# A change to a kernel

A Trainium2 kernel in raw Bass. Each change is traced through the code before it is run; then its result is given, and at the end why.

## The inputs

From the reference program:

~~~python
kernel_name = 'mk_adj_resnorm_d4_adj_r2_a3e782'
~~~

The reference program's inputs, by name, type and shape:

~~~text
x: float32 [64, 128, 128]
adj: float32 [128, 128]
L0_gnn_W1: float32 [256, 128]
L0_gnn_b1: float32 [256]
L0_gnn_g1: float32 [256]
L0_gnn_be1: float32 [256]
L0_gnn_W2: float32 [128, 256]
L0_gnn_b2: float32 [128]
L0_gnn_g2: float32 [128]
L0_gnn_be2: float32 [128]
L1_gnn_W1: float32 [128, 128]
L1_gnn_b1: float32 [128]
L1_gnn_W2: float32 [128, 128]
L1_gnn_b2: float32 [128]
L2_gnn_W_lin: float32 [128, 128]
L2_gnn_W_val: float32 [128, 128]
L2_gnn_a: float32 [4, 32]
L2_gnn_W_out: float32 [128, 128]
L2_gnn_src: int32 [256]
L2_gnn_dst: int32 [256]
L3_gnn_Wg0: float32 [128, 128]
L3_gnn_bg0: float32 [128]
L3_gnn_Wg1: float32 [128, 128]
L3_gnn_bg1: float32 [128]
L3_gnn_Wih: float32 [4, 512, 128]
L3_gnn_Whh: float32 [4, 512, 128]
L3_gnn_bih: float32 [4, 512]
L3_gnn_bhh: float32 [4, 512]
~~~

## The kernel

This version passes the check below. Parts that the changes do not touch are left out, as marked.

~~~python
from contextlib import ExitStack
import numpy as np
import concourse.bass as bass
from concourse import mybir
from concourse.alu_op_type import AluOpType as ALU
FP = mybir.dt.float32
ACT = mybir.ActivationFunctionType
AX = mybir.AxisListType
B, N, D = 64, 128, 128
HID = 256
E = 256
HEADS = 4
DH = D // HEADS
SKIPS = 4
TPG = 4
GW = TPG * D
G = B // TPG
NC0 = HID // 128
EPS = 1e-5
SLOPE = 0.2
COLS = ["b1a", "b1b", "g1a", "g1b", "be1a", "be1b", "b2", "g2", "be2", "l1b1", "l1b2", "bg0", "bg1", "att"]
COL = {name: k for k, name in enumerate(COLS)}
BIH = len(COLS)
BHH = BIH + 4 * SKIPS
NCOL = BHH + 4 * SKIPS
MATS = ["w1a", "w1b", "w2a", "w2b", "l1w1", "l1w2", "wlin", "wval", "wout", "wg0", "wg1"]
MAT = {name: k * 128 for k, name in enumerate(MATS)}
PROBES = 15
PASSES = 3
MID = N // 2
ROUNDS = 2
LEVELS = 7
NUDGE = 1e-10
WY_GAP0 = range(0, 4)
WY_C = {0: 4, 3: 5, 6: 6, 9: 7, 12: 8}
WY_GAP1 = range(9, 12)
WY_D = {0: 12, 3: 13, 6: 14, 9: 15}
assert N == 2 ** LEVELS
CUT = 16
DEFLATE = 2.0 * np.sqrt(2.0) / (8.0 * 2.0 ** -24)
TINY = 1e-30
FAR = 1e30
SMALL, HUGE = 1e-15, 1e15
COUNTED = B // TPG
RUN = 8
RUNS = N // RUN
SETS = [slice(0, B // 2), slice(B // 2, B * 3 // 4), slice(B * 3 // 4, B)]
FIRST, REST = slice(0, B * 3 // 4), slice(B * 3 // 4, B)
L1, L2A, L2B, L3A = 0, G, 2 * G, 3 * G
END = 4 * G + 5
HALF = G // 2
UNIT_B = {1: 4, 2: 8, 3: 8, 4: 8}
BLOCK = 2 * UNIT_B[4] // TPG
UNIT_PAIRS = B // UNIT_B[4] // 2
GATE_FN = [ACT.Sigmoid, ACT.Sigmoid, ACT.Tanh, ACT.Sigmoid]
def build(nc, x, adj, adj_t, cols, mats, wih, whh, edges, out):
    ctx = ExitStack()
    with ctx:
        def sb(name, *shape, dt=FP):
            return ctx.enter_context(nc.sbuf_tensor(name, [N, *shape], dt))
        def sem(name):
            return ctx.enter_context(nc.semaphore(name))
        bank = [ctx.enter_context(nc.psum_tensor(f"bank{k}", [128, 512], FP)) for k in range(8)]
        X = sb("X", B * D)
        H = sb("H", NC0 * B * N)
        V2 = H[:, 0:B * D]
        HT = H[:, B * D:2 * B * D]
        OT = sb("OT", B * N)
# ... lines 69 to 76 left out
        ident = identw[:, 1:N + 1]
# ... lines 78 to 82 left out
        edge_idx = sb("edge_idx", E)
        head_mask = sb("head_mask", HEADS)
        sm = sb("sm", 64)
        AhT = sb("AhT", N)
        RT = sb("RT", 2, N + 1)
        A, unit_cols, XC = RT[:, 0, 0:N], RT[:, 1, 0:N], RT[:, 1, N:N + 1]
        QT = sb("QT", N)
        VB = sb("VB", N)
        VR = [sb(f"VR{h}", N) for h in range(2)]
# ... lines 92 to 95 left out
        WB = sb("WB", N)
# ... lines 97 to 106 left out
        hot = sb("hot", N)
        zup = sb("zup", N)
        Z = sb("Z", N)
        gam = sb("gam", N)
        sg = sb("sg", 96)
        ZT = sb("ZT", N)
        U = sb("U", N)
        UT = sb("UT", N)
        buf = [[sb(f"buf{k}{h}", GW) for h in range(2)] for k in range(3)]
        feed = [sb(f"feed{h}", GW) for h in range(2)]
        wide = [sb(f"wide{h}", 2 * GW) for h in range(2)]
# ... lines 118 to 122 left out
        XY = [buf[1][h][:, 0:2 * N] for h in range(2)]
# ... lines 124 to 144 left out
        both = sb("both", E)
        srcT = sb("srcT", 2, N)
        log_adj = sb("log_adj", E)
        same_f = sb("same_f", E)
        same_b = sb("same_b", E)
        far_f = sb("far_f", E)
        far_b = sb("far_b", E)
        a_blk = sb("a_blk", HEADS)
        le, pr, scf, scb = [OT[:, k * 2 * E:(k + 1) * 2 * E].rearrange("p (c e) -> p c e", c=2) for k in range(4)]
        attn = OT[:, 10 * E:12 * E].rearrange("p (c e) -> p c e", c=2)
        qs = [OT[:, 12 * E + h * GW:12 * E + (h + 1) * GW] for h in range(2)]
        wide2 = [OT[:, 16 * E + h * 2 * GW:16 * E + (h + 1) * 2 * GW] for h in range(2)]
        apad = edge_idx
        bsum = sb("bsum", 4 * SKIPS)
        xs = {w: [[V2[:, (w - 3) * 2048 + (h * w + i) * UNIT_B[w] * (N // w):][:, 0:UNIT_B[w] * (N // w)]
                   for i in range(w)] for h in range(2)] for w in (3, 4)}
        half = sb("half", 2 * UNIT_B[4])
        gate = [OT[:, h * 4 * GW:(h + 1) * 4 * GW].rearrange("p (g c) -> p g c", g=4) for h in range(2)]
        cell = [OT[:, (8 + h) * GW:(9 + h) * GW] for h in range(2)]
# ... lines 164 to 167 left out
        s_mat, s_w, s_edge, s_bis = sem("matrices_in"), sem("lstm_in"), sem("edges_in"), sem("bisected")
# ... lines 169 to 179 left out
        s_ed, s_edp, s_ln = sem("edges_ready"), sem("edges_product"), sem("log_done")
        def stage_sems(prefix, names):
            return {n: sem(f"{prefix}_{n}") for n in names.split()}
        a0 = stage_sems("l0a", "agg agg_copied hid hid_copied centre squared summed step scaled")
        c0 = stage_sems("l0c", "relu mm copied centre squared summed scaled")
        d0 = stage_sems("l0d", "affine tr added")
        f1 = stage_sems("l1", "w_sum w_centred turned turned_copied lin lin_copied ready u normed hid hid_relu val val_copied res added")
        g2 = stage_sems("l2a", "normed tr tr_copied proj q_copied v_copied gath gath_copied lrelu logit")
        x2 = stage_sems("softmax", "padded read exp_in exp attn turned copied")
        h2 = stage_sems("l2b", "vals weighted agg agg_copied res added")
        k3 = stage_sems("l3a", "normed agg agg_copied lin lin_biased lin_relu agg2 agg2_copied lin2 lin2_biased lin2_relu")
        m3 = stage_sems("lstm", "gates ig f gates_read cell tanh_cell h prod xs")
        o3 = stage_sems("out", "tr added stats scaled rstd rstd_step normed_pool normed_act normed_dve")
        wy = stage_sems("wy", "scaled product copied masked")
        block = ctx.enter_context(nc.Block())
        def tile(t, g, k):
            return t[:, bass.ds(g * GW + k * D, D)]
        def group(t, g):
            return t[:, bass.ds(g * GW, GW)]
        def m(name):
            return mat[:, MAT[name]:MAT[name] + 128]
        def c(name):
            return col[:, COL[name]:COL[name] + 1]
        def sc(j):
            return sm[:, j:j + 1]
# ... lines 205 to 207 left out
        def cw(j):
            return colw[:, j:j + 1]
# ... lines 210 to 215 left out
        def win(w, b0, i):
            n = N // w
            return HT.rearrange("p (b t) -> p b t", t=N)[:, bass.ds(b0, UNIT_B[w]), i:i + (n - 1) * w + 1:w]
        def gate_bank(w, h, j):
            if w < SKIPS:
                return bank[4 * (1 - h) + j][:, :]
            return bank[4 + 2 * h + j // 2][:, j % 2 * 256:(j % 2 + 1) * 256]
        def gates_of(i):
            return (0, 2, 3) if i == 0 else (0, 2, 1, 3)
        def out_gate(w, pair, h):
            return gate[h][:, 1 if w == 1 and pair % 2 else 3, :]
        def tanh_of(w, pair, h):
            return hprev[h] if w == 1 and pair % 2 else tcel[h]
        def lin_bank(g):
            return (6, 7, 1, 2, 3, 4, 5)[g % 7]
        def vals_bank(g):
            return 6 if g >= TPG and g % 2 else 2
        def unit(w, pair, i, h):
            return next(f for x, _, _, f in LSTM if x == w) + pair * 2 * w + 2 * i + h
        def copies(w, pair, i, h):
            return (0 if w == 3 else 24) + pair * 2 * w + 2 * i + h
        def cut(t, w):
            n = UNIT_B[w] * (N // w)
            return t[:, 0:n].rearrange("p (b v) -> p b v", b=UNIT_B[w])
        @block.sync
        def _(sp):
            sp.dma_start(adj_sb[:, :], adj).then_inc(s_adj, 16)
            sp.dma_start(adjT_sb[:, :], adj_t).then_inc(s_adj, 16)
            sp.dma_start(col[:, :], cols).then_inc(s_mat, 16)
            sp.dma_start(edge_i[:, :], edges).then_inc(s_edge, 16)
            sp.dma_start(mat[:, :], mats).then_inc(s_mat, 16)
            for k in range(4):
                b0, b1 = k * B // 4, (k + 1) * B // 4
                sp.dma_start(X[:, b0 * D:b1 * D].rearrange("p (b d) -> p b d", d=D),
                             x[b0:b1].rearrange("b n d -> n b d")).then_inc(s_x, 16)
            sp.wait_ge(s_bis, 1)
            sp.dma_start(wih_sb[:, :, :], wih).then_inc(s_w, 16)
            sp.dma_start(whh_sb[:, :, :], whh).then_inc(s_w, 16)
            def store(g):
                sp.dma_start(out[bass.ds(g * TPG, TPG)].rearrange("b n d -> n b d"),
                             group(X, g).rearrange("p (b d) -> p b d", d=D)).then_inc(s_store, 16)
# ... lines 257 to 272 left out
        def _(pool):
# ... lines 274 to 341 left out
            def l0_link(ins):
                l0_steps[0] += 1
                ins.then_inc(a0["step"], 1)
                pool.wait_ge(a0["step"], l0_steps[0])
            def batch_scale(k, width, gamma, beta):
                s1, s2, centre, dev = [tot[:, 2 * j:2 * j + width] for j in range(4)]
                scale, off_ = bnp[:, k:k + width], bnp[:, k + width:k + 2 * width]
                t0, t1 = bnp[:, 8:8 + width], bnp[:, 10:10 + width]
                l0_link(gp.tensor_scalar(s1, s1, 1.0 / (B * N), None, ALU.mult))
                l0_link(gp.tensor_tensor(dev, s1, centre, ALU.add))
                l0_link(gp.tensor_tensor(dev, dev, dev, ALU.mult))
                l0_link(gp.tensor_scalar(s2, s2, 1.0 / (B * N), EPS, ALU.mult, ALU.add))
                l0_link(gp.tensor_tensor(s2, s2, dev, ALU.subtract))
                l0_link(gp.tensor_tensor(t0, s2, half[:, 0:width], ALU.pow))
                l0_link(gp.tensor_tensor(t1, t0, t0, ALU.mult))
                l0_link(gp.tensor_tensor(t1, t1, s2, ALU.mult))
                l0_link(gp.tensor_scalar(t1, t1, -0.5, 1.5, ALU.mult, ALU.add))
                l0_link(gp.tensor_tensor(t0, t0, t1, ALU.mult))
                l0_link(gp.tensor_tensor(scale, gamma, t0, ALU.mult))
                l0_link(gp.tensor_tensor(t1, s1, scale, ALU.mult))
                return gp.tensor_tensor(off_, beta, t1, ALU.subtract)
            pool.wait_ge(s_mat, 2 * 16)
            pool.wait_ge(a0["summed"], 4)
            batch_scale(0, 2, col[:, COL["g1a"]:COL["g1a"] + 2], col[:, COL["be1a"]:COL["be1a"] + 2]
                        ).then_inc(a0["scaled"], 1)
            pool.wait_ge(c0["summed"], 2)
            batch_scale(4, 1, c("g2"), c("be2")).then_inc(c0["scaled"], 1)
            pool.wait_ge(s_bis, 1)
            gp.memset(apad[:, :], 0.0).then_inc(x2["padded"], 1)
            pool.wait_ge(x2["padded"], 1)
            gp.tensor_copy(apad[:, 124:128], a_blk[:, :]).then_inc(x2["padded"], 1)
            done_steps = [0]
            def link(ins):
                done_steps[0] += 1
                ins.then_inc(o3["rstd_step"], 1)
                pool.wait_ge(o3["rstd_step"], done_steps[0])
            def normalise(b):
                gp.tensor_scalar(X[:, b * D:(b + 1) * D], X[:, b * D:(b + 1) * D], mean[:, b:b + 1], rstd[:, b:b + 1],
                                 ALU.subtract, ALU.mult).then_inc(o3["normed_pool"], 1)
            for p in range(UNIT_PAIRS - 1):
                nb = 2 * UNIT_B[4]
                Q = slice(p * nb, (p + 1) * nb)
                me, mo, qe, qo = stx[:, Q, 1], stx[:, Q, 4], stx[:, Q, 2], stx[:, Q, 5]
                pool.wait_ge(o3["stats"], (p + 1) * BLOCK)
                gp.tensor_tensor(lnt[:, 0, Q], me, mo, ALU.subtract).then_inc(o3["rstd_step"], 1)
                gp.tensor_tensor(mean[:, Q], me, mo, ALU.add).then_inc(o3["rstd_step"], 1)
                done_steps[0] += 2
                link(gp.tensor_tensor(lnt[:, 1, Q], qe, qo, ALU.add))
                gp.tensor_tensor(lnt[:, 0, Q], lnt[:, 0, Q], lnt[:, 0, Q], ALU.mult).then_inc(o3["rstd_step"], 1)
                gp.tensor_scalar(mean[:, Q], mean[:, Q], 0.5, None, ALU.mult).then_inc(o3["rstd_step"], 1)
                done_steps[0] += 2
                link(gp.tensor_scalar(lnt[:, 1, Q], lnt[:, 1, Q], 1.0 / D, EPS, ALU.mult, ALU.add))
# ... lines 394 to 405 left out
        CONSTS = 21
        @block.vector
        def _(dve):
# ... lines 409 to 411 left out
            def did(ins):
                n[0] += 1
                ins.then_inc(s_vec, 1)
                return n[0]
            def link(ins):
                dve.wait_ge(s_vec, did(ins))
            def from_pe():
                pes[0] += 1
                dve.wait_ge(s_pe, pes[0])
            def from_sqrt():
                sqs[0] += 1
                dve.wait_ge(s_sqr, sqs[0])
            def from_act():
                acts[0] += 1
                dve.wait_ge(s_act, acts[0])
            def absolute(o, i):
                return v.scalar_tensor_tensor(out=o, in0=i, scalar=-1.0, in1=i, op0=ALU.mult, op1=ALU.max)
            def dot(o, a, b, tmp):
                return v.scalar_tensor_tensor(out=tmp, in0=a, scalar=1.0, in1=b, op0=ALU.mult, op1=ALU.mult,
                                              accum_out=o)
            def axpy(o, a, s, b):
                return v.scalar_tensor_tensor(out=o, in0=a, scalar=s, in1=b, op0=ALU.mult, op1=ALU.add)
# ... lines 434 to 466 left out
            def need(count):
                dve.wait_ge(s_vec, count)
            def finish_norm(Q=slice(0, B)):
                me, mo, qe, qo = stx[:, Q, 1], stx[:, Q, 4], stx[:, Q, 2], stx[:, Q, 5]
                did(v.tensor_tensor(lnt[:, 0, Q], me, mo, ALU.subtract))
                did(v.tensor_tensor(mean[:, Q], me, mo, ALU.add))
                link(v.tensor_tensor(lnt[:, 1, Q], qe, qo, ALU.add))
                did(v.tensor_tensor(lnt[:, 0, Q], lnt[:, 0, Q], lnt[:, 0, Q], ALU.mult))
                did(v.tensor_scalar(mean[:, Q], mean[:, Q], 0.5, None, ALU.mult))
                link(v.tensor_scalar(lnt[:, 1, Q], lnt[:, 1, Q], 1.0 / D, EPS, ALU.mult, ALU.add))
                axpy(lnt[:, 2, Q], lnt[:, 0, Q], 0.25, lnt[:, 1, Q]).then_inc(s_acta, 1)
            def finish_root(Q=slice(0, B)):
                from_act()
                link(v.reciprocal(rstd[:, Q], lnt[:, 3, Q]))
            def normalise(g, signal):
                for k in range(TPG):
                    b = g * TPG + k
                    ins = v.tensor_scalar(tile(X, g, k), tile(X, g, k), mean[:, bass.ds(b, 1)],
                                          rstd[:, bass.ds(b, 1)], ALU.subtract, ALU.mult)
                ins.then_inc(signal, 1)
            seen = [0]
            def row_stats(k=1):
                for b in range(seen[0], min(seen[0] + k, B)):
                    if b % TPG == 0:
                        dve.wait_ge(d0["added"], b // TPG + 1)
                    did(v.bn_stats(stx[:, b, :], X[:, b * D:(b + 1) * D]))
                seen[0] = min(seen[0] + k, B)
            def input_root(Q):
                from_act()
                v.reciprocal(rstd[:, Q], lnt[:, 3, Q]).then_inc(f1["ready"], 1)
            def edges(k):
                if k == 42:
                    dve.wait_ge(f1["w_sum"], 1)
                    axpy(m("l1w1"), bank[5][:, 0:D], -1.0 / D, m("l1w1")).then_inc(f1["w_centred"], 1)
                if k == 2:
                    dve.wait_ge(s_mat, 2 * 16)
                    did(v.tensor_tensor(bsum[:, :], col[:, BIH:BHH], col[:, BHH:NCOL], ALU.add))
                if k == 3:
                    did(v.tensor_scalar(a_blk[:, :], head_mask[:, :], c("att"), None, ALU.mult))
                if k == 4:
                    dve.wait_ge(s_edge, 16)
                    did(v.tensor_copy(ef[:, 0:4], edge_i[:, :]))
                if k == 5:
                    need(n[0])
                    did(v.tensor_scalar(ef[:, 4:5], ef[:, 0:1], float(E), part_idx[:, 0:1], ALU.mult, ALU.add))
                if k == 6:
                    did(v.tensor_scalar(ef[:, 5:6], ef[:, 1:2], float(E), part_idx[:, 0:1], ALU.mult, ALU.add))
                if k == 7:
                    need(n[0])
                    v.tensor_scalar(ef[:, 5:6], ef[:, 5:6], 128.0, None, ALU.add).then_inc(s_ed, 1)
                if k == 11:
                    dve.wait_ge(s_edp, 1)
                    did(v.tensor_copy(key_row, bank[3][:, 0:E]))
                if k == 12:
                    did(v.tensor_copy(b2b[:, :], bank[4][:, 0:D]))
                if k == 13:
                    did(v.tensor_scalar(B0[:, :], bank[4][:, D:2 * D], sc(RS), None, ALU.mult))
                if k == 14:
                    did(v.tensor_scalar(B1T[:, :], bank[4][:, 2 * D:3 * D], c("bg1"), None, ALU.mult))
                if k in (15, 16):
# ... lines 527 to 530 left out
                if k == 17:
                    need(n[0])
                    v.tensor_scalar(perm[:, 0, :], edge_idx[:, :], ef[:, 6:7], None, ALU.is_equal).then_inc(s_ed, 1)
                if k == 18:
                    v.tensor_scalar(perm[:, 1, :], edge_idx[:, :], ef[:, 7:8], None, ALU.is_equal).then_inc(s_ed, 1)
                if k == 23:
                    dve.wait_ge(s_edp, 2)
# ... lines 538 to 567 left out
            for k in range(N - 2):
                J = slice(k + 1, N)
# ... lines 570 to 690 left out
                def chain(ins):
                    count = did(ins)
                    if rnd == ROUNDS - 1:
                        row_stats()
                    need(count)
# ... lines 696 to 711 left out
                def lanes(t, j):
                    return t.rearrange("p d (m j) -> p (d m) j", j=RUN)[:, :, j]
                def both_parts(t):
                    return t.unsqueeze(1).to_broadcast([N, 2, 2 * RUNS])
# ... lines 716 to 871 left out
            def add_and_stats(g, src, ready, signal):
                dve.wait_ge(ready, g + 1)
                v.tensor_tensor(group(X, g), src, group(X, g), ALU.add).then_inc(signal, 1)
                dve.wait_ge(signal, g + 1)
                for k in range(TPG):
                    did(v.bn_stats(stx[:, g * TPG + k, :], tile(X, g, k)))
            def with_row(dst, src, row):
                return v.tensor_tensor(dst.rearrange("p (b d) -> p b d", d=D), src.rearrange("p (b d) -> p b d", d=D),
                                       row[:, :].unsqueeze(1).to_broadcast([N, TPG, D]), ALU.add)
            def norm_sets(t, first):
                for k, at_ in enumerate((HALF, G * 3 // 4, G)):
                    if t == first + at_:
                        need(n[0])
                        finish_norm(SETS[k])
                    if t == first + at_ + 1:
                        finish_root(SETS[k])
            def softmax(part, k):
                if part == 0:
                    dve.wait_ge(s_ln, 1)
                    dve.wait_ge(g2["logit"], (k + 1) * HALF)
                    v.tensor_tensor(le[:, k, :], bank[1][:, 0:E], log_adj[:, :], ALU.add).then_inc(x2["read"], 1)
                    dve.wait_ge(x2["read"], k + 1)
                    did(v.tensor_tensor_scan(scf[:, k, :], far_f[:, :], le[:, k, :], -FAR, ALU.add, ALU.max))
                    link(v.tensor_tensor_scan(scb[:, k, ::-1], far_b[:, ::-1], le[:, k, ::-1], -FAR, ALU.add, ALU.max))
                    link(v.tensor_tensor(scf[:, k, :], scf[:, k, :], scb[:, k, :], ALU.max))
                    v.tensor_tensor(le[:, k, :], le[:, k, :], scf[:, k, :], ALU.subtract).then_inc(x2["exp_in"], 1)
                if part == 1:
                    dve.wait_ge(x2["exp"], k + 1)
                    did(v.tensor_tensor_scan(scf[:, k, :], same_f[:, :], pr[:, k, :], 0.0, ALU.mult, ALU.add))
                    link(v.tensor_tensor_scan(scb[:, k, ::-1], same_b[:, ::-1], pr[:, k, ::-1], 0.0, ALU.mult, ALU.add))
                    link(v.tensor_tensor(scf[:, k, :], scf[:, k, :], scb[:, k, :], ALU.add))
                    did(v.tensor_tensor(scf[:, k, :], scf[:, k, :], pr[:, k, :], ALU.subtract))
                if part == 2:
                    need(n[0])
                    link(v.reciprocal(scb[:, k, :], scf[:, k, :]))
                    v.tensor_tensor(pr[:, k, :], pr[:, k, :], scb[:, k, :], ALU.mult).then_inc(x2["attn"], 1)
                if part == 3:
                    dve.wait_ge(x2["turned"], k + 1)
                    v.tensor_copy(attn[:, :, k * N:(k + 1) * N],
                                  bank[2 if k == 0 else 0][:, 0:E].rearrange("p (c n) -> p c n", c=2)
                                  ).then_inc(x2["copied"], 1)
            for t in range(END):
                norm_sets(t, L1 + 4)
                if t - L1 - 3 in range(G):
                    g = t - L1 - 3
                    dve.wait_ge(f1["val"], g + 1)
                    if g >= 2:
                        dve.wait_ge(f1["res"], g - 1)
                    with_row(buf[2][g % 2][:, :], bank[2][:, :], b2b).then_inc(f1["val_copied"], 1)
                if t - L1 - 4 in range(G):
                    dve.wait_ge(f1["normed"], t - L1 - 3)
                    add_and_stats(t - L1 - 4, bank[3][:, :], f1["res"], f1["added"])
                if t - L2A in range(G):
                    normalise(t - L2A, g2["normed"])
                if t - L2A - 2 in range(G):
                    g = t - L2A - 2
                    dve.wait_ge(g2["proj"], g + 1)
                    if g >= 2:
                        dve.wait_ge(g2["gath"], g - 1)
                    v.tensor_copy(qs[g % 2], bank[5][:, :]).then_inc(g2["q_copied"], 1)
                if t - L2A - 3 in range(G):
                    g = t - L2A - 3
                    dve.wait_ge(g2["gath_copied"], g + 1)
                    v.scalar_tensor_tensor(out=wide[g % 2][:, :], in0=wide[g % 2][:, :], scalar=SLOPE,
                                           in1=wide[g % 2][:, :], op0=ALU.mult, op1=ALU.max).then_inc(g2["lrelu"], 1)
                for k in range(2):
                    softmax(t - (L2A + 4 + HALF * (k + 1)), k)
                norm_sets(t, L2B + 2)
                if t - L2B in range(G):
                    g = t - L2B
                    dve.wait_ge(h2["vals"], g + 1)
                    if g >= 2:
                        dve.wait_ge(h2["agg"], g - 1)
                    if g % HALF == 0:
                        dve.wait_ge(x2["copied"], g // HALF + 1)
                    for k in range(2):
                        ins = v.tensor_tensor(
# ... lines 949 to 968 left out
            def copy_window(w, pair, i, h):
                if w == 3:
                    dve.wait_ge(m3["h"], unit(2, pair, 1, 1) + 1)
                else:
                    dve.wait_ge(m3["h"], unit(3, pair, 2, 1) + 1)
                v.tensor_copy(cut(xs[w][h][i], w), win(w, (pair * 2 + h) * UNIT_B[w], i)).then_inc(m3["xs"], 1)
# ... lines 975 to 987 left out
            def hidden(w, pair, i, h):
                dve.wait_ge(m3["tanh_cell"], unit(w, pair, i, h) + 1)
                dst = cut(hprev[h], w) if i < w - 1 else win(w, (pair * 2 + h) * UNIT_B[w], w - 1)
                v.tensor_tensor(dst, cut(out_gate(w, pair, h), w), cut(tanh_of(w, pair, h), w), ALU.mult).then_inc(m3["h"], 1)
            def residual(g):
                w = slice(g * GW, (g + 1) * GW)
                dve.wait_ge(o3["tr"], g + 1)
                v.tensor_tensor(X[:, w], bank[g % BLOCK][:, :], X[:, w], ALU.add).then_inc(o3["added"], 1)
                dve.wait_ge(o3["added"], g + 1)
            def stats(g, ks):
                for k in ks:
                    b = g * TPG + k
                    ins = v.bn_stats(stx[:, b, :], X[:, b * D:(b + 1) * D])
                if ks[-1] == TPG - 1:
                    ins.then_inc(o3["stats"], 1)
# ... lines 1003 to 1056 left out
        def _(act):
            a = nc.scalar
            asked = [0]
            def ask():
                asked[0] += 1
                act.wait_ge(s_acta, asked[0])
            act.wait_ge(s_sq, 1)
            a.activation(sm[:, SQ:SQ + 2], sm[:, DC:DC + 2], ACT.Sqrt).then_inc(s_sqr, 1)
            def norm_sqrt(Q=slice(0, B)):
                ask()
                a.activation(lnt[:, 3, Q], lnt[:, 2, Q], ACT.Sqrt).then_inc(s_act, 1)
# ... lines 1068 to 1078 left out
            def wy_start():
                act.wait_ge(wy["product"], 1)
                a.activation(NTn, bank[3][:, 0:N], ACT.Copy).then_inc(wy["copied"], 1)
                a.activation(buf[2][1][:, 0:2 * N], bank[3][:, N:3 * N], ACT.Copy)
                a.activation(XY[0][:, 0:N], ident, ACT.Copy)
                a.activation(XY[0][:, N:2 * N], ident, ACT.Copy).then_inc(wy["copied"], 1)
            def wy_keep(h):
                j = h // 2
                act.wait_ge(wy["product"], h + 2)
                if h == 2 * LEVELS:
                    a.activation(G1, bank[3][:, 0:N], ACT.Copy).then_inc(wy["copied"], 1)
                elif h == 2 * LEVELS + 1:
                    a.activation(QT[:, :], bank[4][:, 0:N], ACT.Copy).then_inc(wy["copied"], 1)
                elif h % 2 == 0:
                    a.activation(P1n, bank[3][:, 0:N], ACT.Copy).then_inc(wy["copied"], 1)
                else:
                    a.activation(XY[(j + 1) % 2], bank[4][:, 0:2 * N], ACT.Copy).then_inc(wy["copied"], 1)
            def hid(g, j):
                return H[:, g * GW + j * B * N:g * GW + j * B * N + GW]
# ... lines 1098 to 1174 left out
            def scaled_rows(g):
                act.wait_ge(f1["lin"], g + 1)
                for k in range(TPG):
                    b = g * TPG + k
                    ins = a.activation(tile(HT, g, k), bank[lin_bank(g)][:, k * D:(k + 1) * D], ACT.Copy,
                                       scale=rstd[:, b:b + 1])
                ins.then_inc(f1["lin_copied"], 1)
# ... lines 1182 to 1191 left out
            def norm_sets(t, first):
                for k, at_ in enumerate((HALF, G * 3 // 4, G)):
                    if t == first + at_:
                        norm_sqrt(SETS[k])
            for t in range(END):
                if t - L1 - 2 in range(G):
                    g = t - L1 - 2
                    act.wait_ge(f1["hid"], g + 1)
                    if g >= 2:
                        act.wait_ge(f1["val"], g - 1)
                    a.activation(buf[1][g % 2][:, :], bank[1][:, :], ACT.Relu, bias=c("l1b1")).then_inc(f1["hid_relu"], 1)
                    act.wait_ge(f1["ready"], 3)
                    for k in range(TPG):
                        b = g * TPG + k
                        ins = a.activation(tile(X, g, k), tile(X, g, k), ACT.Identity, scale=rstd[:, b:b + 1],
                                           bias=shift[:, b:b + 1])
                    ins.then_inc(f1["normed"], 1)
                norm_sets(t, L1 + 4)
                if t - L2A - 1 in range(G):
                    g = t - L2A - 1
                    act.wait_ge(g2["tr"], g + 1)
                    if g >= 2:
                        act.wait_ge(g2["proj"], g - 1)
                    a.activation(feed[g % 2][:, :], bank[4][:, :], ACT.Copy).then_inc(g2["tr_copied"], 1)
                if t - L2A - 2 in range(G):
                    g = t - L2A - 2
                    act.wait_ge(g2["proj"], g + 1)
                    a.activation(group(V2, g), bank[6][:, :], ACT.Copy).then_inc(g2["v_copied"], 1)
                if t - L2A - 3 in range(G):
                    g = t - L2A - 3
                    act.wait_ge(g2["gath"], g + 1)
                    if g >= 2:
                        act.wait_ge(g2["logit"], g - 1)
                    for k, half_bank in enumerate((bank[7], bank[0])):
                        ins = a.activation(wide[g % 2][:, k * GW:(k + 1) * GW], half_bank[:, :], ACT.Copy)
                    ins.then_inc(g2["gath_copied"], 1)
                for k in range(2):
                    if t == L2A + 4 + HALF * (k + 1):
                        act.wait_ge(x2["exp_in"], k + 1)
                        a.activation(pr[:, k, :], le[:, k, :], ACT.Exp).then_inc(x2["exp"], 1)
                if t - L2B - 1 in range(G):
                    g = t - L2B - 1
                    act.wait_ge(h2["agg"], g + 1)
                    if g >= 2:
                        act.wait_ge(h2["res"], g - 1)
                    a.activation(buf[0][g % 2][:, :], bank[4][:, :], ACT.Copy).then_inc(h2["agg_copied"], 1)
                norm_sets(t, L2B + 2)
                if t - L3A - 1 in range(G):
                    g = t - L3A - 1
                    act.wait_ge(k3["agg"], g + 1)
                    if g >= 2:
                        act.wait_ge(k3["lin"], g - 1)
                    a.activation(buf[1][g % 2][:, :], bank[0][:, :], ACT.Copy).then_inc(k3["agg_copied"], 1)
                if t - L3A - 2 in range(G):
                    g = t - L3A - 2
# ... lines 1247 to 1277 left out
            def tanh_cell(w, pair, i, h):
                act.wait_ge(m3["cell"], unit(w, pair, i, h) + 1)
                a.activation(cut(tanh_of(w, pair, h), w), cut(cell[h], w), ACT.Tanh).then_inc(m3["tanh_cell"], 1)
# ... lines 1281 to 1312 left out
        def _(pe):
            t = nc.tensor
            asked = [0]
            def ask():
                asked[0] += 1
                pe.wait_ge(s_ask, asked[0])
            def spread(dst, column, sel):
                return t.matmul(dst, column.to_broadcast([N, N]), sel, start=True, stop=True)
            def turn(dst, src):
                return t.transpose(dst, src, ident)
            def turn_col(dst, column):
                return t.transpose(dst, column.to_broadcast([N, N]), ident)
            ask()
            turn_col(bank[0][:, 0:N], sc(DI))
            turn_col(bank[0][:, N:2 * N], sc(DI1)).then_inc(s_pe, 1)
            def edges(k):
                if k == 7:
                    pe.wait_ge(s_ed, 1)
                    turn_col(bank[3][:, 0:N], ef[:, 4:5])
                if k == 8:
                    turn_col(bank[3][:, N:2 * N], ef[:, 5:6])
                if k == 9:
                    pe.wait_ge(s_mat, 2 * 16)
                    turn_col(bank[4][:, 0:N], c("l1b2"))
                    turn_col(bank[4][:, N:2 * N], c("bg0"))
                if k == 10:
                    turn_col(bank[4][:, 2 * N:3 * N], sc(RS)).then_inc(s_edp, 1)
                if k == 18:
                    pe.wait_ge(s_ed, 3)
                if k in (18, 19):
                    t.matmul(bank[3][:, 0:E], ef[:, k - 18:k - 17].to_broadcast([N, N]), perm[:, k - 18, :],
                             start=(k == 18), stop=(k == 19))
# ... lines 1345 to 1359 left out
            for k in range(N - 2):
                J = slice(k + 1, N)
# ... lines 1362 to 1473 left out
            def rows(g):
                return range(g * TPG, (g + 1) * TPG)
            for t_ in range(END):
# ... lines 1477 to 1506 left out
                if t_ - L2A - 1 in range(G):
                    g = t_ - L2A - 1
                    pe.wait_ge(g2["normed"], g + 1)
                    if g:
                        pe.wait_ge(g2["tr_copied"], g)
                    for k, b in enumerate(rows(g)):
                        ins = turn(bank[4][:, k * N:(k + 1) * N], X[:, b * D:(b + 1) * D])
                    ins.then_inc(g2["tr"], 1)
                if t_ - L2A - 2 in range(G):
                    g = t_ - L2A - 2
                    pe.wait_ge(g2["tr_copied"], g + 1)
                    if g:
                        pe.wait_ge(g2["q_copied"], g)
                        pe.wait_ge(g2["v_copied"], g)
                    for k in range(TPG):
                        xt = feed[g % 2][:, k * N:(k + 1) * N]
                        t.matmul(bank[5][:, k * D:(k + 1) * D], xt, m("wlin"), start=True, stop=True)
                        ins = t.matmul(bank[6][:, k * D:(k + 1) * D], xt, m("wval"), start=True, stop=True)
                    ins.then_inc(g2["proj"], 1)
                if t_ - L2A - 3 in range(G):
                    g = t_ - L2A - 3
                    pe.wait_ge(g2["q_copied"], g + 1)
                    if g:
                        pe.wait_ge(g2["gath_copied"], g)
                    else:
                        pe.wait_ge(f1["u"], 1)
                    for k in range(TPG):
                        ins = t.matmul((bank[7], bank[0])[k // 2][:, (k % 2) * E:(k % 2 + 1) * E],
                                       qs[g % 2][:, k * D:(k + 1) * D], both[:, :], start=True, stop=True)
                    ins.then_inc(g2["gath"], 1)
                if t_ - L2A - 4 in range(G):
                    g = t_ - L2A - 4
                    pe.wait_ge(g2["lrelu"], g + 1)
                    if g == 0:
                        pe.wait_ge(x2["padded"], 2)
                        pe.wait_ge(f1["hid_relu"], G)
                    if g == HALF:
                        pe.wait_ge(x2["read"], 1)
                    for k, b in enumerate(rows(g)):
                        i = b % (B // 2)
                        ins = t.matmul(bank[1][:, 0:E], apad[:, 124 - i * HEADS:252 - i * HEADS],
                                       wide[g % 2][:, k * E:(k + 1) * E], start=(i == 0), stop=(i == B // 2 - 1))
                    ins.then_inc(g2["logit"], 1)
                for k in range(2):
                    if t_ == L2A + 7 + HALF * (k + 1):
                        pe.wait_ge(x2["attn"], k + 1)
                        pe.wait_ge(f1["val_copied"] if k == 0 else g2["gath_copied"], G)
                        for ch in range(2):
                            ins = turn(bank[2 if k == 0 else 0][:, ch * N:(ch + 1) * N], pr[:, k, ch * N:(ch + 1) * N])
                        ins.then_inc(x2["turned"], 1)
                if t_ - L2B in range(G):
                    g = t_ - L2B
                    v0 = vals_bank(g)
                    if g == 0:
                        pe.wait_ge(x2["copied"], 1)
                        pe.wait_ge(f1["added"], G)
                    elif g == TPG + 1:
                        pe.wait_ge(g2["v_copied"], G)
                        pe.wait_ge(g2["gath_copied"], G)
                    elif g > TPG:
                        pe.wait_ge(h2["weighted"], g - 1)
                    else:
                        pe.wait_ge(h2["weighted"], g)
                    pe.wait_ge(g2["v_copied"], g + 1)
                    for k in range(2):
                        ins = t.matmul(bank[v0 + k][:, :], dst_hot[:, k * N:(k + 1) * N], group(V2, g),
                                       start=True, stop=True)
                    ins.then_inc(h2["vals"], 1)
                if t_ - L2B - 1 in range(G):
# ... lines 1576 to 1579 left out
                    else:
                        pe.wait_ge(g2["tr_copied"], G)
                    for k in range(TPG):
                        for ch in range(2):
# ... lines 1584 to 1637 left out
            def turn_out(g):
                p = g // BLOCK
                pe.wait_ge(m3["h"], unit(4, p, 3, g % BLOCK * TPG // UNIT_B[4]) + 1)
                if g >= BLOCK:
                    pe.wait_ge(o3["added"], g - BLOCK + 1)
                else:
                    pe.wait_ge(m3["gates_read"], unit(4, 0, 0, 0))
                for k in range(TPG):
                    b = g * TPG + k
                    ins = turn(bank[g % BLOCK][:, k * N:(k + 1) * N], HT[:, b * N:(b + 1) * N])
                ins.then_inc(o3["tr"], 1)
# ... lines 1649 to 1691 left out
def kernel(**inputs):
# ... lines 1693 to 1698 left out
    args = {k: nc.dram_tensor(k, a.shape, _mybir.dt.from_np(a.dtype), kind="ExternalInput").ap()
            for k, a in arrays.items()}
    out = nc.dram_tensor("out", (B, N, D), _mybir.dt.float32, kind="ExternalOutput").ap()
# ... lines 1702 to 1726 left out
~~~

## The check

Each version is built for the chip and then run in the instruction-level simulator with its race detector on. The run must end, and the outputs must be finite and agree with the reference within bounds. A version can fail by a data race, a semaphore race, a deadlock, NaN or inf, wrong values, a read of memory that it has not written, or a refusal by the build. The simulator fills memory that was never written with NaN and refuses most reads of bytes that still belong to an earlier tile.

## Change 1, to the kernel above

~~~diff
--- before.py
+++ after.py
@@ -49,6 +49,7 @@
 L1, L2A, L2B, L3A = 0, G, 2 * G, 3 * G
 END = 4 * G + 5
 HALF = G // 2
+NODE_SETS = [(0, HALF - 1), (HALF, G - 4), (G - 3, G - 1)]
 UNIT_B = {1: 4, 2: 8, 3: 8, 4: 8}
 BLOCK = 2 * UNIT_B[4] // TPG
 UNIT_PAIRS = B // UNIT_B[4] // 2
@@ -149,12 +150,14 @@
         same_b = sb("same_b", E)
         far_f = sb("far_f", E)
         far_b = sb("far_b", E)
-        a_blk = sb("a_blk", HEADS)
+        att_row = sb("att_row", D)
+        w_att = sb("w_att", HEADS)
         le, pr, scf, scb = [OT[:, k * 2 * E:(k + 1) * 2 * E].rearrange("p (c e) -> p c e", c=2) for k in range(4)]
+        rows_e = OT[:, 8 * E:10 * E].rearrange("p (c x) -> p c x", c=2)
+        node_att = OT[:, 24 * E:24 * E + B * HEADS]
         attn = OT[:, 10 * E:12 * E].rearrange("p (c e) -> p c e", c=2)
         qs = [OT[:, 12 * E + h * GW:12 * E + (h + 1) * GW] for h in range(2)]
         wide2 = [OT[:, 16 * E + h * 2 * GW:16 * E + (h + 1) * 2 * GW] for h in range(2)]
-        apad = edge_idx
         bsum = sb("bsum", 4 * SKIPS)
         xs = {w: [[V2[:, (w - 3) * 2048 + (h * w + i) * UNIT_B[w] * (N // w):][:, 0:UNIT_B[w] * (N // w)]
                    for i in range(w)] for h in range(2)] for w in (3, 4)}
@@ -184,8 +187,8 @@
         c0 = stage_sems("l0c", "relu mm copied centre squared summed scaled")
         d0 = stage_sems("l0d", "affine tr added")
         f1 = stage_sems("l1", "w_sum w_centred turned turned_copied lin lin_copied ready u normed hid hid_relu val val_copied res added")
-        g2 = stage_sems("l2a", "normed tr tr_copied proj q_copied v_copied gath gath_copied lrelu logit")
-        x2 = stage_sems("softmax", "padded read exp_in exp attn turned copied")
+        g2 = stage_sems("l2a", "normed tr tr_copied proj q_copied v_copied gath weights node node_copied relu logit")
+        x2 = stage_sems("softmax", "rows read exp_in exp attn turned copied")
         h2 = stage_sems("l2b", "vals weighted agg agg_copied res added")
         k3 = stage_sems("l3a", "normed agg agg_copied lin lin_biased lin_relu agg2 agg2_copied lin2 lin2_biased lin2_relu")
         m3 = stage_sems("lstm", "gates ig f gates_read cell tanh_cell h prod xs")
@@ -228,6 +231,8 @@
             return hprev[h] if w == 1 and pair % 2 else tcel[h]
         def lin_bank(g):
             return (6, 7, 1, 2, 3, 4, 5)[g % 7]
+        def node_bank(g):
+            return 3 if NODE_SETS[1][0] <= g <= NODE_SETS[1][1] else 1
         def vals_bank(g):
             return 6 if g >= TPG and g % 2 else 2
         def unit(w, pair, i, h):
@@ -366,10 +371,6 @@
                         ).then_inc(a0["scaled"], 1)
             pool.wait_ge(c0["summed"], 2)
             batch_scale(4, 1, c("g2"), c("be2")).then_inc(c0["scaled"], 1)
-            pool.wait_ge(s_bis, 1)
-            gp.memset(apad[:, :], 0.0).then_inc(x2["padded"], 1)
-            pool.wait_ge(x2["padded"], 1)
-            gp.tensor_copy(apad[:, 124:128], a_blk[:, :]).then_inc(x2["padded"], 1)
             done_steps = [0]
             def link(ins):
                 done_steps[0] += 1
@@ -501,8 +502,13 @@
                 if k == 2:
                     dve.wait_ge(s_mat, 2 * 16)
                     did(v.tensor_tensor(bsum[:, :], col[:, BIH:BHH], col[:, BHH:NCOL], ALU.add))
-                if k == 3:
-                    did(v.tensor_scalar(a_blk[:, :], head_mask[:, :], c("att"), None, ALU.mult))
+                if k == 43:
+                    need(did(v.tensor_tensor(zup[:, :], m("wlin"), att_row[:, :], ALU.mult)))
+                    did(v.tensor_reduce(hot[:, 0:HEADS], zup[:, :].rearrange("p (h d) -> p h d", d=DH), AX.X, ALU.add))
+                if k == 44:
+                    need(n[0])
+                    v.tensor_scalar(w_att[:, :], hot[:, 0:HEADS], SLOPE / (1.0 - SLOPE), None, ALU.mult
+                                    ).then_inc(g2["weights"], 1)
                 if k == 4:
                     dve.wait_ge(s_edge, 16)
                     did(v.tensor_copy(ef[:, 0:4], edge_i[:, :]))
@@ -517,6 +523,8 @@
                 if k == 11:
                     dve.wait_ge(s_edp, 1)
                     did(v.tensor_copy(key_row, bank[3][:, 0:E]))
+                if k == 11:
+                    did(v.tensor_scalar(att_row[:, :], bank[4][:, 3 * D:4 * D], 1.0 - SLOPE, None, ALU.mult))
                 if k == 12:
                     did(v.tensor_copy(b2b[:, :], bank[4][:, 0:D]))
                 if k == 13:
@@ -888,7 +896,7 @@
             def softmax(part, k):
                 if part == 0:
                     dve.wait_ge(s_ln, 1)
-                    dve.wait_ge(g2["logit"], (k + 1) * HALF)
+                    dve.wait_ge(x2["rows"], k + 1)
                     v.tensor_tensor(le[:, k, :], bank[1][:, 0:E], log_adj[:, :], ALU.add).then_inc(x2["read"], 1)
                     dve.wait_ge(x2["read"], k + 1)
                     did(v.tensor_tensor_scan(scf[:, k, :], far_f[:, :], le[:, k, :], -FAR, ALU.add, ALU.max))
@@ -923,17 +931,15 @@
                     add_and_stats(t - L1 - 4, bank[3][:, :], f1["res"], f1["added"])
                 if t - L2A in range(G):
                     normalise(t - L2A, g2["normed"])
-                if t - L2A - 2 in range(G):
-                    g = t - L2A - 2
-                    dve.wait_ge(g2["proj"], g + 1)
-                    if g >= 2:
-                        dve.wait_ge(g2["gath"], g - 1)
-                    v.tensor_copy(qs[g % 2], bank[5][:, :]).then_inc(g2["q_copied"], 1)
                 if t - L2A - 3 in range(G):
                     g = t - L2A - 3
-                    dve.wait_ge(g2["gath_copied"], g + 1)
-                    v.scalar_tensor_tensor(out=wide[g % 2][:, :], in0=wide[g % 2][:, :], scalar=SLOPE,
-                                           in1=wide[g % 2][:, :], op0=ALU.mult, op1=ALU.max).then_inc(g2["lrelu"], 1)
+                    w = wide[g % 2][:, :]
+                    dve.wait_ge(g2["relu"], g + 1)
+                    link(v.tensor_tensor(w.rearrange("p (x d) -> p x d", d=D), w.rearrange("p (x d) -> p x d", d=D),
+                                         att_row[:, :].unsqueeze(1).to_broadcast([N, 2 * TPG, D]), ALU.mult))
+                    v.tensor_reduce(rows_e[:, :, g * TPG * HEADS:(g + 1) * TPG * HEADS],
+                                    w.rearrange("p (c x d) -> p c x d", c=2, d=DH), AX.X, ALU.add
+                                    ).then_inc(g2["logit"], 1)
                 for k in range(2):
                     softmax(t - (L2A + 4 + HALF * (k + 1)), k)
                 norm_sets(t, L2B + 2)
@@ -1212,10 +1218,15 @@
                     act.wait_ge(g2["tr"], g + 1)
                     if g >= 2:
                         act.wait_ge(g2["proj"], g - 1)
+                    if g >= 2:
+                        act.wait_ge(g2["node"], g - 1)
                     a.activation(feed[g % 2][:, :], bank[4][:, :], ACT.Copy).then_inc(g2["tr_copied"], 1)
                 if t - L2A - 2 in range(G):
                     g = t - L2A - 2
                     act.wait_ge(g2["proj"], g + 1)
+                    if g >= 2:
+                        act.wait_ge(g2["gath"], g - 1)
+                    a.activation(qs[g % 2], bank[5][:, :], ACT.Copy).then_inc(g2["q_copied"], 1)
                     a.activation(group(V2, g), bank[6][:, :], ACT.Copy).then_inc(g2["v_copied"], 1)
                 if t - L2A - 3 in range(G):
                     g = t - L2A - 3
@@ -1223,8 +1234,14 @@
                     if g >= 2:
                         act.wait_ge(g2["logit"], g - 1)
                     for k, half_bank in enumerate((bank[7], bank[0])):
-                        ins = a.activation(wide[g % 2][:, k * GW:(k + 1) * GW], half_bank[:, :], ACT.Copy)
-                    ins.then_inc(g2["gath_copied"], 1)
+                        ins = a.activation(wide[g % 2][:, k * GW:(k + 1) * GW], half_bank[:, :], ACT.Relu)
+                    ins.then_inc(g2["relu"], 1)
+                    for first, last in NODE_SETS:
+                        if g == last:
+                            cols = slice(first * TPG * HEADS, (last + 1) * TPG * HEADS)
+                            act.wait_ge(g2["node"], g + 1)
+                            a.activation(node_att[:, cols], bank[node_bank(g)][:, cols], ACT.Copy
+                                         ).then_inc(g2["node_copied"], 1)
                 for k in range(2):
                     if t == L2A + 4 + HALF * (k + 1):
                         act.wait_ge(x2["exp_in"], k + 1)
@@ -1335,6 +1352,7 @@
                     pe.wait_ge(s_mat, 2 * 16)
                     turn_col(bank[4][:, 0:N], c("l1b2"))
                     turn_col(bank[4][:, N:2 * N], c("bg0"))
+                    turn_col(bank[4][:, 3 * N:4 * N], c("att"))
                 if k == 10:
                     turn_col(bank[4][:, 2 * N:3 * N], sc(RS)).then_inc(s_edp, 1)
                 if k == 18:
@@ -1525,32 +1543,39 @@
                     ins.then_inc(g2["proj"], 1)
                 if t_ - L2A - 3 in range(G):
                     g = t_ - L2A - 3
+                    if g == 0:
+                        pe.wait_ge(f1["hid_relu"], G)
+                        pe.wait_ge(g2["weights"], 1)
+                    if g == HALF:
+                        pe.wait_ge(f1["added"], G)
+                    if g == NODE_SETS[2][0]:
+                        pe.wait_ge(x2["read"], 1)
+                    for k, b in enumerate(rows(g)):
+                        ins = t.matmul(bank[node_bank(g)][:, b * HEADS:(b + 1) * HEADS], feed[g % 2][:, k * N:(k + 1) * N], w_att[:, :],
+                                       start=True, stop=True)
+                    ins.then_inc(g2["node"], 1)
                     pe.wait_ge(g2["q_copied"], g + 1)
                     if g:
-                        pe.wait_ge(g2["gath_copied"], g)
+                        pe.wait_ge(g2["relu"], g)
                     else:
                         pe.wait_ge(f1["u"], 1)
-                    for k in range(TPG):
-                        ins = t.matmul((bank[7], bank[0])[k // 2][:, (k % 2) * E:(k % 2 + 1) * E],
-                                       qs[g % 2][:, k * D:(k + 1) * D], both[:, :], start=True, stop=True)
+                    for k in range(2):
+                        ins = t.matmul((bank[7], bank[0])[k][:, :], both[:, k * N:(k + 1) * N], qs[g % 2],
+                                       start=True, stop=True)
                     ins.then_inc(g2["gath"], 1)
-                if t_ - L2A - 4 in range(G):
-                    g = t_ - L2A - 4
-                    pe.wait_ge(g2["lrelu"], g + 1)
-                    if g == 0:
-                        pe.wait_ge(x2["padded"], 2)
-                        pe.wait_ge(f1["hid_relu"], G)
-                    if g == HALF:
-                        pe.wait_ge(x2["read"], 1)
-                    for k, b in enumerate(rows(g)):
-                        i = b % (B // 2)
-                        ins = t.matmul(bank[1][:, 0:E], apad[:, 124 - i * HEADS:252 - i * HEADS],
-                                       wide[g % 2][:, k * E:(k + 1) * E], start=(i == 0), stop=(i == B // 2 - 1))
-                    ins.then_inc(g2["logit"], 1)
+                for k in range(2):
+                    if t_ == L2A + 3 + HALF * (k + 1):
+                        pe.wait_ge(g2["logit"], (k + 1) * HALF)
+                        pe.wait_ge(g2["node_copied"], 1 + 2 * k)
+                        t.matmul(bank[1][:, 0:E], node_att[:, k * N:(k + 1) * N], both[:, :], start=True, stop=False)
+                        for ch in range(2):
+                            ins = t.matmul(bank[1][:, ch * N:(ch + 1) * N], rows_e[:, ch, k * N:(k + 1) * N], ident,
+                                           start=False, stop=(ch == 1))
+                        ins.then_inc(x2["rows"], 1)
                 for k in range(2):
                     if t_ == L2A + 7 + HALF * (k + 1):
                         pe.wait_ge(x2["attn"], k + 1)
-                        pe.wait_ge(f1["val_copied"] if k == 0 else g2["gath_copied"], G)
+                        pe.wait_ge(f1["val_copied"] if k == 0 else g2["relu"], G)
                         for ch in range(2):
                             ins = turn(bank[2 if k == 0 else 0][:, ch * N:(ch + 1) * N], pr[:, k, ch * N:(ch + 1) * N])
                         ins.then_inc(x2["turned"], 1)
@@ -1560,9 +1585,10 @@
                     if g == 0:
                         pe.wait_ge(x2["copied"], 1)
                         pe.wait_ge(f1["added"], G)
+                        pe.wait_ge(g2["node_copied"], 2)
                     elif g == TPG + 1:
                         pe.wait_ge(g2["v_copied"], G)
-                        pe.wait_ge(g2["gath_copied"], G)
+                        pe.wait_ge(g2["relu"], G)
                     elif g > TPG:
                         pe.wait_ge(h2["weighted"], g - 1)
                     else:
~~~

### Trace

1. The diff in order.
 - `NODE_SETS` = (0,7), (8,12), (13,15).
 - Tiles: `a_blk` and alias `apad` go. `att_row` (128 columns) and `w_att` (4) arrive, with `rows_e` at OT 8E:10E and `node_att` at OT 24E:25E.
 - Semaphores: `gath_copied` and `lrelu` become `weights`, `node`, `node_copied`, `relu`. `padded` becomes `rows`.
 - `node_bank` gives bank 3 for g 8..12, else bank 1.
 - Pool: the `s_bis` wait and the padding of `edge_idx` go.
 - DVE edges: `att_row` at k=11, weights at k=43 and 44, using `zup` and `hot`.
 - DVE loop: softmax waits `rows`; the q copy leaves; multiply and reduce replace the leaky max.
 - ACT: a `node` wait before `feed`, the q copy, Relu, and node copies.
 - PE: att turn into bank 4 columns 384:512, node products, swapped gather operands, a rows product, renamed waits.

2. Algebra. leaky(x) = S·x + (1−S)·relu(x). `att_row` holds (1−S)·att in every partition. `zup` = wlin·`att_row`; reducing 32 columns per head and scaling by S/(1−S) gives `w_att` = S·wlin·att. The node product is feedᵀ @ `w_att`, a [node, 4] block at column 4b. The rows product adds `node_att`ᵀ @ `both`, the linear part, to each transposed `rows_e` chunk. Result row is (b%32)·4+h, which is what `apad[:, 124-i*4:252-i*4]` selected. The two forms agree.

3. Shapes. The gather is lhsT `both[:, k*N:(k+1)*N]` [128,128] and rhs `qs` [128,512], so the output [edge, 4×128] fills one 2 KiB bank. Bank 7 holds edges 0..127, bank 0 the rest. `wide` is therefore (c, tile, head, 32). The reduce takes [p,2,16,32] to `rows_e[:, :, 16g:16g+16]`; g=0 gives 0:16, g=7 gives 112:128, g=15 gives 240:256. The broadcast multiply is [N,8,128] on all three operands. Operands are fp32 and Pool touches no PSUM.

4. OT overlap. le, pr, scf and scb take 0:8E, attn 10E:12E, qs 12E:16E, wide2 16E:24E. `rows_e` and `node_att` fit the gaps, and 25E = 6400 is below 8192. The later `gate` reaches 4096 columns and `cell` 5120; they belong to the LSTM, after the softmax that consumes both tiles. Earlier OT users are in lines left out.

5. Does `att_row` read written data? PE writes bank 4 columns 384:512 at k=9, before the k=10 turn carries `s_edp`. The Trainium skill says matmuls complete in program order. DVE waits `s_edp` 1 at k=11, directly before the read. `mat` was waited for at k=2. The k=43 product is followed by `need(did(...))`, and k=44 has `need(n[0])` before reading `hot`. The printed edge code contains waits at 17 and 42 between `att_row` and its reader. Whether `hot` or `zup` holds live data then is in the omitted lines; the printed lines show no such use.

6. Bank 1, first set. g=0 at t=19 waits `hid_relu` 16, clearing the last hidden read. Products 0..7 fill columns 0:128. Each start clears bits but not data, so earlier node values remain. ACT at t=26 waits `node` 8 and copies, making `node_copied` 1. The next node writes, g=8..12, go to bank 3 after `f1["added"]` 16. At t=27 PE waits `logit` 8 and `node_copied` 1 before starting the rows product in bank 1. No simultaneous engine access is left there.

7. The later sets. g=12 at t=31 completes bank 3; ACT copies 128:208, giving `node_copied` 2. The vals product into banks 2 and 3 at t=32 waits for that 2. g=13 at t=32 waits `x2["read"]` 1 before writing bank 1 columns 208:256. ACT copies after `node` 16, giving 3. PE at t=35 waits `logit` 16 and `1 + 2*1` = 3. Column ranges 0:128, 128:208, 208:256 cover everything exactly once.

8. Accumulation of the rows. The first product starts over columns 0:256; the halves then use start=False. By the Trainium skill's PSUM page, set bits make those add, and stop has no observed effect on hardware. Only the last half carries stop=True. All three lie in one bank, and `rows` increments on the last instruction. Nothing else writes bank 1 between them.

9. Could moving the q copy to ACT cycle? At t=16+1+g: ACT needs `tr` g+1 and `node` g−1 for `feed`. PE in the same t does tr g, then proj g−1 (needing `tr_copied` g and `q_copied` g−1 from earlier turns), then node g−2, which needs nothing from ACT's current turn. So `node` g−1 arrives. ACT then copies q of g−1 with `gath` g−2, an earlier turn. PE's gath g−2 needs `q_copied` g−1 and `relu` g−2, both earlier. ACT's Relu follows gath. g=2, g=8 and g=15 show the same direction.

10. Softmax order. `logit` 8 comes from DVE at t=26, `rows` 1 from PE at t=27, and its DVE read is at t=28. PE's g=13 wait for `read` is at t=32. The second round is t=34, 35, 36. At t=31 the turn of round 0 needs `attn` 1 from DVE t=30. No backward edge appears.

11. Buffer reuse. `feed[g%2]` is rewritten after proj and node of g−2. `qs` is rewritten after gath of g−2, since `gath` ≥ g−1. `wide` is rewritten by ACT after `logit` ≥ g−1, the reduce of g−2, and the in-place multiply is fenced by `link`. Bank 5 is guarded by `q_copied`, bank 6 by `v_copied`, banks 7 and 0 by `relu`. The destination of the weighted product is in omitted lines.

12. Removed Pool waits. `s_bis` guarded the overwrite of `edge_idx`, which is gone too. The next Pool writes wait `o3["stats"]`, much later. `padded`, `lrelu` and `gath_copied` have no printed waiter left. `hid_relu` G moved to the node product, ahead of any bank 1 write.

13. Space and names. SBUF grows by 512 bytes, semaphores by two; no total can be formed. `cols` becomes local in the ACT function, where no printed line reads the DRAM argument; `w` in the DVE function meets no printed clash.

14. Weighing. The riskiest new access is the node product into bank 3, then reused by vals; `pe.wait_ge(g2["node_copied"], 2)` closes it. Remaining doubt sits on scratch use of `hot` and `zup` and on OT users out of view. No printed line yields a fault, so a pass is forecast.

Verdict before the run: it passes the check (chance of passing: 86 in 100).

### Result

The version passed the check. It also gave the right result on a Trainium2 chip.

## Why change 1 passed

A near version failed with a data race:

~~~text
PsumBankConflict: PSUM bank conflict (core 0): PE WRITE(bank3) and the earlier DVE READ(bank3) both use PSUM bank 3, partitions 0-31, and nothing orders them: the earlier instruction is DVE instruction #3614 and engine PE is only synchronized with DVE instructions through #3612.
Prior Instruction I-9822 : DVE TensorTensor out=[dt.float32@OT_set+4608:[[8192, 128], [1, 512]]] in=[dt.float32@bank3_set:[[512, 128], [1, 512]], dt.float32@OT_set+2848:[[8192, 128], [1, 16], [0, 32]]] op=AluOpType.mult  update:S[l2b_weighted]++1
[cut]
~~~

From that version to this one (the hunks that bear on the fault; 2 others are left out):

~~~diff
--- before.py
+++ after.py
@@ -231,4 +232,6 @@
         def lin_bank(g):
             return (6, 7, 1, 2, 3, 4, 5)[g % 7]
+        def node_bank(g):
+            return 3 if NODE_SETS[1][0] <= g <= NODE_SETS[1][1] else 1
         def vals_bank(g):
             return 6 if g >= TPG and g % 2 else 2
@@ -895,5 +898,5 @@
                     dve.wait_ge(s_ln, 1)
                     dve.wait_ge(x2["rows"], k + 1)
-                    v.tensor_tensor(le[:, k, :], bank[3][:, 0:E], log_adj[:, :], ALU.add).then_inc(x2["read"], 1)
+                    v.tensor_tensor(le[:, k, :], bank[1][:, 0:E], log_adj[:, :], ALU.add).then_inc(x2["read"], 1)
                     dve.wait_ge(x2["read"], k + 1)
                     did(v.tensor_tensor_scan(scf[:, k, :], far_f[:, :], le[:, k, :], -FAR, ALU.add, ALU.max))
@@ -1544,7 +1548,9 @@
                         pe.wait_ge(g2["weights"], 1)
                     if g == HALF:
-                        pe.wait_ge(g2["node_copied"], 1)
+                        pe.wait_ge(f1["added"], G)
+                    if g == NODE_SETS[2][0]:
+                        pe.wait_ge(x2["read"], 1)
                     for k, b in enumerate(rows(g)):
-                        ins = t.matmul(bank[1][:, b * HEADS:(b + 1) * HEADS], feed[g % 2][:, k * N:(k + 1) * N], w_att[:, :],
+                        ins = t.matmul(bank[node_bank(g)][:, b * HEADS:(b + 1) * HEADS], feed[g % 2][:, k * N:(k + 1) * N], w_att[:, :],
                                        start=True, stop=True)
                     ins.then_inc(g2["node"], 1)
@@ -1561,12 +1567,8 @@
                     if t_ == L2A + 3 + HALF * (k + 1):
                         pe.wait_ge(g2["logit"], (k + 1) * HALF)
-                        pe.wait_ge(g2["node_copied"], k + 1)
-                        if k == 0:
-                            pe.wait_ge(f1["added"], G)
-                        else:
-                            pe.wait_ge(x2["read"], 1)
-                        t.matmul(bank[3][:, 0:E], node_att[:, k * N:(k + 1) * N], both[:, :], start=True, stop=False)
+                        pe.wait_ge(g2["node_copied"], 1 + 2 * k)
+                        t.matmul(bank[1][:, 0:E], node_att[:, k * N:(k + 1) * N], both[:, :], start=True, stop=False)
                         for ch in range(2):
-                            ins = t.matmul(bank[3][:, ch * N:(ch + 1) * N], rows_e[:, ch, k * N:(k + 1) * N], ident,
+                            ins = t.matmul(bank[1][:, ch * N:(ch + 1) * N], rows_e[:, ch, k * N:(k + 1) * N], ident,
                                            start=False, stop=(ch == 1))
                         ins.then_inc(x2["rows"], 1)
@@ -1584,4 +1586,5 @@
                         pe.wait_ge(x2["copied"], 1)
                         pe.wait_ge(f1["added"], G)
+                        pe.wait_ge(g2["node_copied"], 2)
                     elif g == TPG + 1:
                         pe.wait_ge(g2["v_copied"], G)
~~~

The place most easily broken is the second rows product, at `t_ == L2A + 3 + HALF * (k + 1)`, t_ = 35 for k = 1. By then the vals products of groups 0 to 2 (t_ = 32 to 34) have filled banks 2 and 3, and DVE's weighted products read them.

The near version wrote that rows product to `bank[3][:, 0:E]`. Its waits were `logit` 16, `node_copied` 2 and `read` 1. PE's latest wait on `weighted` was 2, so group 2's read of bank 3 was open. `logit` 16 comes from DVE at t = 34, just before group 2's weighted pair. The message agrees: PE is synchronized through #3612 and the reader is #3614. Its input OT+2848 is 2560 + 256 + 32, which is `attn` chunk 1, group 2. The unordered writer is likely the first rows matmul.

Here that product goes to `bank[1][:, 0:E]`, which vals never uses, and softmax reads it there. Bank 3 takes only node products of groups 8 to 12, at t_ = 27 to 31. `pe.wait_ge(g2["node_copied"], 2)` closes them before vals. Bank 1 is reused for groups 13 to 15 only after `pe.wait_ge(x2["read"], 1)`. The PSUM page supplies the rule: order accesses by bank and quadrant, even at disjoint columns.

The trace in hindsight. The forecast was right. Steps 6 to 8 decided it: node and rows products in bank 1, node groups 8 to 12 in bank 3, and the waits `read` 1, `node_copied` 2 and `node_copied` 3. Recounted: t = 26, 27, 31, 32 and 35, columns 128:208 and 208:256, 512 bytes and two semaphores all hold. The trace never set the second rows product against the weighted reads of bank 3. Its bank 1 account covers this version all the same. The doubts over `hot`, `zup` and other OT users (steps 4, 5, 14) and over the weighted destination (step 11) rested on left-out lines; the simulator pass settles them for the checker, and the chip run gave the right result.

To carry over. When a product moves to another PSUM bank in a software-pipelined loop, list every other user of that bank in the same turns, and check that the writing engine has waited for the last read, not the one before it. Disjoint columns give no protection.
